# A change to a kernel

A Trainium2 kernel in Tile. Each change is traced through the code before it is run; then its result is given, and at the end why.

## The inputs

From the reference program:

~~~python
kernel_name = 'mk_macaron_d1_jaxref_r8_ac37a9'
_drawn_inputs = setup_inputs
def setup_inputs(seed: int=0):
    np.random.seed(seed)
    _w = jnp.asarray
    def _L0_attn_setup():
        import jax, jax.numpy as jnp
        import numpy as np
        D_MODEL = 128
        NUM_HEADS = 16
        D_K = D_MODEL // NUM_HEADS
        BATCH, SEQ = (2, 256)
        key = jax.random.key(seed)
        k = jax.random.split(key, 5)
        std = np.sqrt(2.0 / (D_MODEL + D_MODEL)).astype(np.float32)
        return {'x': jax.random.normal(k[0], (BATCH, SEQ, D_MODEL), dtype=jnp.float32), 'WQ': jax.random.normal(k[1], (D_MODEL, D_MODEL), dtype=jnp.float32) * std, 'WK': jax.random.normal(k[2], (D_MODEL, D_MODEL), dtype=jnp.float32) * std, 'WV': jax.random.normal(k[3], (D_MODEL, D_MODEL), dtype=jnp.float32) * std, 'WO': jax.random.normal(k[4], (D_MODEL, D_MODEL), dtype=jnp.float32) * std}
    _L0_attn_in = _L0_attn_setup()
    def _L0_ffn_setup():
        import jax, jax.numpy as jnp
        import numpy as np
        B, T, D, H, E, TOPK = (2, 256, 128, 256, 8, 2)
        key = jax.random.key(seed)
        ks = jax.random.split(key, 5)
        s_in = 1.0 / np.sqrt(D)
        s_hid = 1.0 / np.sqrt(H)
        return {'x': jax.random.normal(ks[0], (B, T, D), dtype=jnp.float32), 'gate_w': jax.random.normal(ks[1], (E, D), dtype=jnp.float32) * s_in, 'w1': jax.random.normal(ks[2], (E, H, D), dtype=jnp.float32) * s_in, 'w2': jax.random.normal(ks[3], (E, D, H), dtype=jnp.float32) * s_hid, 'w3': jax.random.normal(ks[4], (E, H, D), dtype=jnp.float32) * s_in}
    _L0_ffn_in = _L0_ffn_setup()
    _d = {'L0_attn_x': _L0_attn_in['x'], 'L0_attn_WQ': _L0_attn_in['WQ'], 'L0_attn_WK': _L0_attn_in['WK'], 'L0_attn_WV': _L0_attn_in['WV'], 'L0_attn_WO': _L0_attn_in['WO'], 'L0_ffn_gate_w': _L0_ffn_in['gate_w'], 'L0_ffn_w1': _L0_ffn_in['w1'], 'L0_ffn_w2': _L0_ffn_in['w2'], 'L0_ffn_w3': _L0_ffn_in['w3']}
    _x0 = _d['L0_attn_x']
    _d['L0_attn_x'] = jax.random.normal(jax.random.fold_in(jax.random.key(seed), 1), (16, 256, 128), dtype=_x0.dtype)
    del _x0
    return _d
def setup_inputs(seed=0):
    import zlib
    import numpy as np
    out = dict(_drawn_inputs(seed))
    spreads = {}
    factors = {}
    for name, (base, spread) in spreads.items():
        noise = np.random.default_rng([zlib.crc32(name.encode()), seed]).standard_normal(out[name].shape)
        drawn = base * np.exp(spread * noise) if base else spread * noise
        out[name] = jnp.asarray(drawn.astype(out[name].dtype))
    for name, factor in factors.items():
        out[name] = (out[name] * factor).astype(out[name].dtype)
    return out
~~~

## The kernel

This version passes the check below.

~~~python
import itertools
from contextlib import ExitStack
import concourse.bass as bass
import concourse.tile as tile
from concourse import mybir
from concourse.bass import ts
from concourse.masks import make_identity
from concourse._compat import with_exitstack
FP = mybir.dt.float32
BF = mybir.dt.bfloat16
I32 = mybir.dt.int32
AF = mybir.ActivationFunctionType
ALU = mybir.AluOpType
AX = mybir.AxisListType
PSUM = bass.MemoryType.PSUM
P = 128
NB, SEQ, D = 16, 256, 128
NH, DK = 16, 8
NE, NHID = 8, 256
NHC = NHID // P
NG = NH // 4
SET = (0, 0, 0, 1)
AT = (0, DK + 1, 2 * (DK + 1), 0)
BLK = 512
NBLK = NB * SEQ // BLK
TPB = BLK // P
NT = NB * SEQ // P
EPS = 1e-5
NHALF = 2
HBLK = NBLK // NHALF
HT = NT // NHALF
JG = 3
NJG = 13
NJ = JG * NJG
MASKED = -1e30
@with_exitstack
def macaron_kernel(
    ctx: ExitStack,
    tc: tile.TileContext,
    x: bass.AP,
    wq: bass.AP,
    wk: bass.AP,
    wv: bass.AP,
    wo: bass.AP,
    gate_w: bass.AP,
    w1: bass.AP,
    w3: bass.AP,
    w2: bass.AP,
    out: bass.AP,
):
    nc = tc.nc
    const = ctx.enter_context(tc.tile_pool(name="const", bufs=1))
    xpool = ctx.enter_context(tc.tile_pool(name="xpool", bufs=1))
    tpool = ctx.enter_context(tc.tile_pool(name="tpool", bufs=2))
    work = ctx.enter_context(tc.tile_pool(name="work", bufs=2))
    small = ctx.enter_context(tc.tile_pool(name="small", bufs=3))
    xs = []
    for t in range(NBLK):
        xs.append(xpool.tile([P, TPB, D], FP, tag=f"x{t}", name=f"x{t}"))
    def load_x(h):
        for t in range(h * HBLK, (h + 1) * HBLK):
            nc.sync.dma_start(
                out=xs[t], in_=x[ts(t, BLK), :].rearrange("(c p) d -> p c d", p=P)
            )
    sorted_x = [tc.dram_tile([NJ * P, D], FP, name=f"sorted_x{h}") for h in range(NHALF)]
    sorted_y = [tc.dram_tile([NJ * P, D], FP, name=f"sorted_y{h}") for h in range(NHALF)]
    zeros = const.tile([P, NJG * D], FP)
    nc.vector.memset(zeros, 0.0)
    def clear(h):
        rows = sorted_x[h].rearrange("(p c) d -> p (c d)", p=P)
        for n in range(JG):
            nc.sync.dma_start(out=rows[:, ts(n, NJG * D)], in_=zeros)
    gw_sb = const.tile([D, NE], FP)
    nc.scalar.dma_start(out=gw_sb, in_=gate_w)
    load_x(0)
    clear(0)
    load_x(1)
    w13_sb = const.tile([D, NE, 2, NHID], FP)
    w2_sb = const.tile([P, NHC, NE, D], FP)
    w13_f = w13_sb.rearrange("d e w h -> d (e w h)")
    w2_f = w2_sb.rearrange("p c e d -> p (c e d)")
    for n, w in enumerate((w1, w3)):
        nc.sync.dma_start(out=w13_sb[:, :, n, :], in_=w.rearrange("d (e h) -> d e h", h=NHID))
    nc.sync.dma_start(out=w2_sb, in_=w2)
    clear(1)
    wq_in = const.tile([D, NG, 4, 32], FP)
    wk_in = const.tile([D, NG, 4, 32], FP)
    wv_sb = const.tile([D, D], FP)
    wo_sb = const.tile([D, D], FP)
    nc.sync.dma_start(out=wq_in.rearrange("d g i c -> d (g i c)"), in_=wq)
    nc.sync.dma_start(out=wk_in.rearrange("d g i c -> d (g i c)"), in_=wk)
    nc.sync.dma_start(out=wv_sb, in_=wv)
    nc.sync.dma_start(out=wo_sb, in_=wo)
    ident = const.tile([P, P], FP)
    make_identity(nc, ident)
    ident_b = const.tile([P, P], BF)
    nc.vector.tensor_copy(ident_b, ident)
    mask_f = const.tile([P, P], FP)
    nc.gpsimd.memset(mask_f, 0.0)
    nc.gpsimd.affine_select(
        out=mask_f,
        in_=mask_f,
        compare_op=ALU.is_ge,
        fill=MASKED,
        base=0,
        pattern=[[-1, P]],
        channel_multiplier=1,
    )
    mask_two = const.tile([P, 2, P], BF)
    for i in range(2):
        nc.vector.tensor_copy(mask_two[:, i, :], mask_f)
    mask_qk = mask_two.rearrange("p i c -> p (i c)")
    rows4 = ident.rearrange("p (i c) -> p i c", c=32)
    own4 = const.tile([P, 4], FP)
    k_bias = const.tile([P, 2], FP)
    nc.vector.tensor_reduce(own4, rows4[:, :, DK : 3 * (DK + 1) : DK + 1], AX.X, ALU.add)
    nc.vector.tensor_reduce(k_bias[:, 0:1], own4, AX.X, ALU.add, negate=True)
    nc.vector.tensor_reduce(k_bias[:, 1:2], ident[:, DK::32], AX.X, ALU.add, negate=True)
    q_own = const.tile([P, NG], FP)
    for j in range(NG):
        nc.vector.tensor_reduce(own4, rows4[:, :, AT[j] : AT[j] + DK], AX.X, ALU.add)
        nc.vector.tensor_reduce(q_own[:, j : j + 1], own4, AX.X, ALU.add)
    neg_half = const.tile([P, TPB], FP)
    nc.gpsimd.memset(neg_half, -0.5)
    rank = const.tile([P, HT, NE], FP)
    for e in range(NE):
        nc.gpsimd.memset(rank[:, :, e], float(NE - e))
    ones_b = const.tile([P, P], BF)
    nc.vector.memset(ones_b, 1.0)
    before_f = const.tile([P, P], FP)
    nc.gpsimd.memset(before_f, 1.0)
    nc.gpsimd.affine_select(
        out=before_f,
        in_=before_f,
        compare_op=ALU.is_gt,
        fill=0.0,
        base=0,
        pattern=[[1, P]],
        channel_multiplier=-1,
    )
    before_b = const.tile([P, P], BF)
    nc.vector.tensor_copy(before_b, before_f)
    zero8 = const.tile([P, NE], FP)
    nc.vector.memset(zero8, 0.0)
    scans = []
    for i in range(2):
        sc = const.tile([P, NE + HT, NE], FP, tag=f"scan{i}", name=f"scan{i}")
        nc.vector.memset(sc, 0.0)
        scans.append(sc)
    jgrid_i = const.tile([1, NJG * 4, NE], I32)
    nc.gpsimd.iota(
        jgrid_i, pattern=[[JG, NJG], [1, 4], [0, NE]], base=0, channel_multiplier=0
    )
    jgrid = const.tile([1, NJG * 4, NE], FP)
    nc.vector.tensor_copy(jgrid, jgrid_i)
    logits = const.tile([P, NT, NE], FP)
    def moments(t):
        return finished(moments_in_steps(t))
    def finished(steps):
        while True:
            try:
                next(steps)
            except StopIteration as e:
                return e.value
    def moments_in_steps(t):
        xt = xs[t]
        st = small.tile([P, TPB, 6], FP, tag="bnst", name="st")
        mv = small.tile([P, TPB, 2], FP, tag="bnmv", name="mv")
        for c in range(TPB):
            if c == TPB // 2:
                yield
            nc.vector.bn_stats(st[:, c, :], xt[:, c, :])
            nc.vector.bn_aggr(mv[:, c, :], st[:, c, :])
        ve = small.tile([P, TPB], FP, tag="ve", name="ve")
        nc.vector.tensor_scalar(ve, mv[:, :, 1], EPS, None, ALU.add)
        rstd = small.tile([P, TPB], FP, tag="rstd", name="rstd")
        nc.gpsimd.tensor_tensor(rstd, ve, neg_half, ALU.pow)
        return mv, rstd
    def normed_by(t, mv, rstd):
        xn = xpool.tile([P, TPB, D], FP, tag=f"xn{t}", name=f"xn{t}")
        for c in range(TPB):
            nc.vector.tensor_scalar(
                xn[:, c, :],
                xs[t][:, c, :],
                mv[:, c, 0:1],
                rstd[:, c : c + 1],
                ALU.subtract,
                ALU.mult,
            )
        return xn
    def norm_in_steps(t):
        mv, rstd = yield from moments_in_steps(t)
        yield
        return normed_by(t, mv, rstd)
    def transposed(t, xn, ps):
        pt = ps.tile([P, BLK], FP, tag="misc", name="pt")
        for c in range(TPB):
            nc.tensor.transpose(pt[:, ts(c, P)], xn[:, c, :], ident)
        xnT = tpool.tile([D, BLK], FP, tag=f"xnT{t % 2}", name=f"xnT{t}")
        nc.scalar.copy(xnT, pt)
        return xnT
    def gate_logits(t, xnT, ps):
        pl = ps.tile([P, TPB, NE], FP, tag="misc", name="pl")
        for c in range(TPB):
            nc.tensor.matmul(
                out=pl[:, c, :], lhsT=xnT[:, ts(c, P)], rhs=gw_sb, start=True, stop=True
            )
        nc.vector.tensor_copy(logits[:, ts(t, TPB), :], pl)
    def route(h, ps):
        return finished(route_in_steps(h, ps))
    def route_in_steps(h, ps):
        full = [P, HT, NE]
        lg = logits[:, ts(h, HT), :]
        def new(name, shape=full, dt=FP, bufs=2):
            return work.tile(shape, dt, tag=f"g_{name}", name=name, bufs=bufs)
        def over(v):
            return v.unsqueeze(2).to_broadcast(full)
        def first_max(v, n):
            m = new(f"m{n}", [P, HT])
            nc.vector.tensor_reduce(m, v, AX.X, ALU.max)
            r = new(f"r{n}")
            nc.vector.tensor_tensor(r, v, over(m), ALU.is_equal)
            nc.vector.tensor_tensor(r, r, rank, ALU.mult)
            rm = new(f"rm{n}", [P, HT])
            nc.vector.tensor_reduce(rm, r, AX.X, ALU.max)
            hot = new(f"hot{n}")
            nc.vector.tensor_tensor(hot, r, over(rm), ALU.is_equal)
            return m, hot
        m1, hot1 = first_max(lg, 1)
        yield
        rest = new("rest")
        nc.vector.scalar_tensor_tensor(rest, hot1, -3.0e38, lg, ALU.mult, ALU.add)
        m2, hot2 = first_max(rest, 2)
        yield
        both = new("both", full, BF)
        nc.vector.tensor_tensor(both, hot1, hot2, ALU.add)
        bf = both.rearrange("p t e -> p (t e)")
        pc = ps.tile([P, HT, NE], FP, tag="misc", name="pc")
        nc.tensor.matmul(
            out=pc.rearrange("p t e -> p (t e)"), lhsT=ones_b, rhs=bf, start=True, stop=True
        )
        pos = ps.tile([P, HT, NE], FP, tag="misc", name="pos")
        nc.tensor.matmul(
            out=pos.rearrange("p t e -> p (t e)"), lhsT=before_b, rhs=bf, start=True, stop=True
        )
        yield
        src = scans[0]
        nc.vector.tensor_copy(src[:, NE:, :], pc)
        for n in range(4):
            dst = scans[(n + 1) % 2]
            s = 1 << n
            nc.vector.tensor_tensor(
                dst[:, NE:, :], src[:, NE:, :], src[:, NE - s : NE - s + HT, :], ALU.add
            )
            src = dst
        yield
        count = src[:, NE + HT - 1, :]
        ci = new("ci", [P, NE], I32)
        nc.vector.tensor_scalar(ci, count, float(P - 1), None, ALU.add)
        nc.vector.tensor_scalar(ci, ci, 7, None, ALU.arith_shift_right)
        nt = new("nt", [P, NE])
        nc.vector.tensor_copy(nt, ci)
        upto = new("upto", [P, NE])
        nc.vector.tensor_tensor_scan(upto, nt, zero8, 0.0, ALU.add, ALU.add)
        base = new("base", [P, NE])
        nc.vector.tensor_tensor(base, upto, nt, ALU.subtract)
        row = new("row")
        nc.vector.scalar_tensor_tensor(
            row,
            base.unsqueeze(1).to_broadcast(full),
            float(P),
            src[:, NE - 1 : NE - 1 + HT, :],
            ALU.mult,
            ALU.add,
        )
        nc.vector.tensor_tensor(row, row, pos, ALU.add)
        yield
        rows = new("rows", [P, 2, HT])
        pick = new("pick")
        for n, hot in enumerate((hot1, hot2)):
            nc.vector.tensor_tensor(pick, hot, row, ALU.mult)
            nc.vector.tensor_reduce(rows[:, n, :], pick, AX.X, ALU.add)
        rowi = new("rowi", [P, 2, HT], I32)
        nc.vector.tensor_copy(rowi, rows)
        yield
        past = new("past", [1, NJG * 4, NE])
        nc.vector.tensor_tensor(
            past, jgrid, upto[0:1, :].unsqueeze(1).to_broadcast([1, NJG * 4, NE]), ALU.is_ge
        )
        ej = new("ej", [1, NJG * 4])
        nc.vector.tensor_reduce(ej, past, AX.X, ALU.add)
        eji = new("eji", [1, NJG * 4], I32)
        nc.vector.tensor_scalar(eji, ej, float(NE - 1), None, ALU.min)
        d = new("d", [P, HT])
        nc.vector.tensor_tensor(d, m2, m1, ALU.subtract)
        ex = new("ex", [P, HT])
        nc.scalar.activation(ex, d, AF.Exp)
        den = new("den", [P, HT])
        nc.vector.tensor_scalar(den, ex, 2.0, 2.0, ALU.mult, ALU.add)
        c = new("c", [P, 2, HT])
        nc.vector.reciprocal(c[:, 0, :], den)
        nc.vector.tensor_tensor(c[:, 1, :], ex, c[:, 0, :], ALU.mult)
        return rowi, eji, c
    def scatter(h, xns, rowi):
        key = f"scatter{h}{groups[h]}"
        groups[h] += 1
        for t in range(HT):
            for n in range(2):
                i = nc.gpsimd.indirect_dma_start(
                    out=sorted_x[h],
                    out_offset=bass.IndirectOffsetOnAxis(ap=rowi[:, n, t : t + 1], axis=0),
                    in_=xns[t // TPB][:, t % TPB, :],
                    in_offset=None,
                )
                apart(i, key)
                yield
    groups = [0] * NHALF
    def apart(i, key):
        tc.declare_no_dep(i.ins, group=key, reason="rows of their own")
        tc.add_to_no_dep_group(key, i.ins)
    def experts(h, eji, ps_x, ps_h, ps_t, ps_y):
        loaded, xTs, hs, gs, gTs, es = {}, {}, {}, {}, {}, {}
        ys = {}
        def load(g):
            xg = work.tile([P, JG, D], FP, tag="xg", name="xg", bufs=3)
            nc.sync.dma_start(
                out=xg, in_=sorted_x[h][ts(g, JG * P), :].rearrange("(c p) d -> p c d", p=P)
            )
            loaded[g] = xg
        def turn(g):
            px = ps_x.tile([P, JG, P], FP, tag="x", name="px")
            xg = loaded.pop(g)
            for c in range(JG):
                nc.tensor.transpose(px[:, c, :], xg[:, c, :], ident)
            xT = work.tile([D, JG, P], FP, tag="xgT", name="xgT", bufs=2)
            nc.scalar.copy(xT, px)
            xTs[g] = xT
            _, es[g] = nc.values_load_multi_w_load_instructions(
                eji[0:1, 4 * g : 4 * g + JG],
                engines=[mybir.EngineType.PE],
                min_val=0,
                max_val=NE - 1,
                skip_runtime_bounds_check_because="the values are held within the experts",
            )
        def hidden(j):
            g, c = divmod(j, JG)
            ph = ps_h.tile([P, 2, NHID], FP, tag="h", name="ph")
            nc.tensor.matmul(
                out=ph.rearrange("p w h -> p (w h)"),
                lhsT=xTs[g][:, c, :],
                rhs=w13_f[:, bass.ds(es[g][c] * (2 * NHID), 2 * NHID)],
                start=True,
                stop=True,
            )
            gt = work.tile([P, NHID], FP, tag="gt", name="gt", bufs=4)
            nc.scalar.activation(gt, ph[:, 0, :], AF.Silu)
            gs[j] = gt
            return ph
        def gated(j, ph):
            nc.vector.tensor_tensor(gs[j], gs[j], ph[:, 1, :], ALU.mult)
        def flip(j):
            pt = ps_t.tile([P, NHC, P], FP, tag="t", name="pgt")
            gt = gs.pop(j)
            for hc in range(NHC):
                nc.tensor.transpose(pt[:, hc, :], gt[:, ts(hc, P)], ident)
            gT = work.tile([P, NHC, P], FP, tag="gT", name="gT", bufs=3)
            nc.vector.tensor_copy(gT, pt)
            gTs[j] = gT
            return gT
        def project(j):
            g, c = divmod(j, JG)
            if c == 0:
                ys[g] = ps_y.tile([P, JG, D], FP, tag="y", name="py")
            gT = gTs.pop(j)
            for hc in range(NHC):
                nc.tensor.matmul(
                    out=ys[g][:, c, :],
                    lhsT=gT[:, hc, :],
                    rhs=w2_f[:, bass.ds(es[g][c] * D + hc * (NE * D), D)],
                    start=(hc == 0),
                    stop=(hc == NHC - 1),
                )
            if c == JG - 1:
                yg = work.tile([P, JG, D], FP, tag="yg", name="yg", bufs=3)
                nc.scalar.copy(yg, ys.pop(g))
                nc.sync.dma_start(
                    out=sorted_y[h][ts(g, JG * P), :].rearrange("(c p) d -> p c d", p=P), in_=yg
                )
        load(0)
        load(1)
        turn(0)
        for j in range(NJ + 3):
            ph = hidden(j) if j < NJ else None
            if j < NJ and j % JG == 0:
                g = j // JG
                if g + 2 < NJG:
                    load(g + 2)
                if g + 1 < NJG:
                    turn(g + 1)
            gT = flip(j - 2) if 0 <= j - 2 < NJ else None
            if ph is not None:
                gated(j, ph)
            if 0 <= j - 3:
                project(j - 3)
            yield gT
    def combine(h, rowi, c, after_block):
        late = []
        def add():
            t, n, yt = late.pop(0)
            b, k = divmod(t, TPB)
            xt = xs[h * HBLK + b]
            nc.vector.scalar_tensor_tensor(
                xt[:, k, :], yt, c[:, n, t : t + 1], xt[:, k, :], ALU.mult, ALU.add
            )
            if k == TPB - 1 and n == 1:
                after_block(h * HBLK + b)
        for t in range(HT):
            for n in range(2):
                yt = work.tile([P, D], FP, tag="yt", name="yt", bufs=8)
                nc.gpsimd.indirect_dma_start(
                    out=yt,
                    out_offset=None,
                    in_=sorted_y[h],
                    in_offset=bass.IndirectOffsetOnAxis(ap=rowi[:, n, t : t + 1], axis=0),
                )
                late.append((t, n, yt))
                if len(late) > 4:
                    add()
                yield
        while late:
            add()
    tick = const.tile([P, 1], FP)
    def step_after(result, transfers):
        nc.gpsimd.tensor_copy(tick, result)
        next(transfers, None)
    def ffn(routes, beside, between=lambda: None):
        with (
            tc.tile_pool(name="ps_x", bufs=2, space=PSUM) as ps_x,
            tc.tile_pool(name="ps_h", bufs=2, space=PSUM) as ps_h,
            tc.tile_pool(name="ps_t", bufs=2, space=PSUM) as ps_t,
            tc.tile_pool(name="ps_y", bufs=2, space=PSUM) as ps_y,
        ):
            for h, (_, eji, _) in enumerate(routes):
                with tc.manual_schedule(
                    engines={
                        mybir.EngineType.PE,
                        mybir.EngineType.Pool,
                        mybir.EngineType.DVE,
                        mybir.EngineType.Activation,
                    }
                ):
                    for j, gT in enumerate(experts(h, eji, ps_x, ps_h, ps_t, ps_y)):
                        if gT is not None:
                            step_after(gT[:, 0, 0:1], beside[h])
                        if h == 0 and j == 4:
                            between()
                for _ in beside[h]:
                    pass
    def attention(transfers):
        with (
            tc.tile_pool(name="ps_s", bufs=1, space=PSUM) as ps_s,
            tc.tile_pool(name="ps_o", bufs=1, space=PSUM) as ps_o,
            tc.tile_pool(name="ps_m", bufs=2, space=PSUM) as ps_m,
        ):
            NP = NH // 2
            normed, ahead, xns, routes = {}, {}, [], []
            qps, kps, qms = {}, {}, {}
            moves = [transfers]
            def ready(t):
                ahead[t] = yield from norm_in_steps(t)
                yield
            def project(b):
                if b % 2 == 0:
                    normed[b // 2] = transposed(b // 2, ahead[b // 2], ps_m)
                    yield
                xT = normed[b // 2][:, ts(b % 2, SEQ)]
                va = vaugs[b % 3]
                pv = ps_m.tile([P, 2, D], FP, tag="misc", name="pv")
                for kt in range(2):
                    nc.tensor.matmul(
                        out=pv[:, kt, :], lhsT=xT[:, ts(kt, P)], rhs=wv_sb, start=True, stop=True
                    )
                va6 = va.rearrange("p k (j m i) c -> p (k j) m i c", j=2, m=2)
                pv6 = pv.rearrange("p k (j m i c) -> p (k j) m i c", j=2, m=2, i=4)
                for m in range(2):
                    nc.scalar.copy(va6[:, :, m, :, 16 * m : 16 * m + DK], pv6[:, :, m, :, :])
                yield
                qp = qps[b] = work.tile([P, NG, SEQ], FP, tag="qp", name="qp", bufs=3)
                kp = kps[b] = work.tile([P, 2, SEQ], FP, tag="kp", name="kp", bufs=3)
                for w_sb, to in zip(placed, (qp, kp)):
                    pp = ps_m.tile([P, 2, SEQ], FP, tag="misc", name="pp")
                    for i in range(2):
                        nc.tensor.matmul(
                            out=pp[:, i, :], lhsT=w_sb[:, i, :], rhs=xT, start=True, stop=True
                        )
                    if to is qp:
                        for j in range(NG):
                            nc.scalar.activation(
                                qp[:, j, :], pp[:, SET[j], :], AF.Copy, scale=q_own[:, j : j + 1]
                            )
                    else:
                        for i in range(2):
                            nc.scalar.activation(
                                kp[:, i, :], pp[:, i, :], AF.Identity, bias=k_bias[:, i : i + 1]
                            )
                    yield
            def first_scores(b, p, s):
                j, i0 = p // 2, 2 * (p % 2)
                qp, kp = qps[b], kps[b]
                for to, q, k in ((slice(0, 256), 1, slice(0, 256)), (slice(256, 384), 0, slice(0, 128))):
                    for u in range(2):
                        r = slice(32 * (i0 + u), 32 * (i0 + u) + 32)
                        nc.tensor.matmul(
                            out=s[u][:, to],
                            lhsT=qp[r, j, ts(q, P)],
                            rhs=kp[r, SET[j], k],
                            start=(q == 1),
                            stop=False,
                        )
                    yield
            def second_scores(b, p, s):
                j, i0 = p // 2, 2 * (p % 2)
                qm, kp = qms[b], kps[b]
                for to, k, q in ((slice(0, 128), 1, slice(128, 256)), (slice(128, 384), 0, slice(0, 256))):
                    for u in range(2):
                        r = slice(32 * (i0 + u), 32 * (i0 + u) + 32)
                        nc.tensor.matmul(
                            out=s[:, u, to],
                            lhsT=kp[r, SET[j], ts(k, P)],
                            rhs=qm[r, j, q],
                            start=True,
                            stop=True,
                        )
                    yield
            def maxima(b, p, s):
                j, i0 = p // 2, 2 * (p % 2)
                for u in range(2):
                    nc.tensor.matmul(
                        out=s[u][:, 128:384], lhsT=ident_b, rhs=mask_qk, start=False, stop=True
                    )
                for u in range(2):
                    nc.vector.tensor_reduce(
                        tops[b % 2][:, j, i0 + u, :],
                        s[u][:, 0:384].rearrange("p (n k) -> p n k", k=P),
                        AX.X,
                        ALU.max,
                    )
            def weights(s):
                pT = work.tile([P, 2, 384], FP, tag="pT", name="pT", bufs=5)
                nc.scalar.activation(pT, s[:, :, 0:384], AF.Exp, scale=DK**-0.5)
                for u in range(2):
                    nc.gpsimd.affine_select(
                        out=pT[:, u, 0:256].rearrange("p (n q) -> p n q", q=P),
                        in_=pT[:, u, 0:256].rearrange("p (n q) -> p n q", q=P),
                        compare_op=ALU.is_ge,
                        fill=0.0,
                        base=0,
                        pattern=[[0, 2], [1, P]],
                        channel_multiplier=-1,
                    )
                next(moves[0], None)
                return pT
            def scores(b, p):
                s2 = ps_s.tile([P, 2, 512], FP, tag="w", name="sw") if b >= 0 else None
                s1 = None
                if b + 1 < NB:
                    s1 = [ps_s.tile([P, 512], FP, tag="m", name="sm", bufs=3) for _ in range(2)]
                one = first_scores(b + 1, p ^ 1, s1) if s1 is not None else iter(())
                two = second_scores(b, p, s2) if s2 is not None else iter(())
                for _ in range(2):
                    next(one, None)
                    next(two, None)
                if s1 is not None:
                    maxima(b + 1, p ^ 1, s1)
                return weights(s2) if s2 is not None else None
            def gather_tops(b, jj):
                m, top = mpads[b % 2], tops[b % 2]
                for jx in (2 * jj, 2 * jj + 1):
                    at = AT[jx] + DK
                    nc.vector.tensor_tensor(
                        m[:, 1, jx, :, at], top[:, jx, :, 0], top[:, jx, :, 1], ALU.max
                    )
                    nc.vector.tensor_copy(m[:, 0, jx, :, at], top[:, jx, :, 2])
            def fold(b, jj):
                m = mpads[b % 2]
                if jj == 0:
                    qms[b] = work.tile([P, NG, SEQ], FP, tag="qm", name="qm")
                pm = ps_m.tile([P, 2, SEQ], FP, tag="misc", name="pm")
                for i in range(2):
                    for q in range(2):
                        nc.tensor.transpose(
                            pm[:, i, ts(q, P)],
                            m[:, q, 2 * jj + i, :, :].rearrange("p i c -> p (i c)"),
                            ident,
                        )
                nc.vector.tensor_tensor(
                    qms[b][:, ts(jj, 2), :], qps[b][:, ts(jj, 2), :], pm, ALU.add
                )
            def values(b, j, pTs, o):
                va = vaugs[b % 3]
                for kt, at, q in ((0, slice(128, 384), slice(0, 256)), (1, slice(0, 128), slice(128, 256))):
                    for i in range(4):
                        nc.tensor.matmul(
                            out=o[32 * i : 32 * i + 32, j // 2, q],
                            lhsT=va[:, kt, 4 * j + i, :],
                            rhs=pTs[i // 2][:, i % 2, at],
                            start=(j % 2 == 0 and kt == 0),
                            stop=(j % 2 == 1 and kt == 1),
                        )
            def finish(b, o):
                oT = work.tile([P, 2, SEQ], FP, tag="oT", name="oT")
                nc.scalar.copy(oT, o)
                yield
                pq = ps_m.tile([P, 2, 2, P], FP, tag="misc", name="pq")
                for q in range(2):
                    for jj in range(2):
                        nc.tensor.transpose(pq[:, q, jj, :], oT[:, jj, ts(q, P)], ident)
                heads = pq.rearrange("p q j (i m c) -> p (q j) i m c", i=4, m=2)
                rc = small.tile([P, 4, 4, 2], FP, tag="rc", name="rc")
                nc.vector.reciprocal(rc, heads[:, :, :, :, DK])
                on = work.tile([P, 2, D], FP, tag="on", name="on")
                on6 = on.rearrange("p q (j m i c) -> p (q j) m i c", j=2, m=2, i=4)
                for m in range(2):
                    nc.vector.tensor_tensor(
                        on6[:, :, m, :, :],
                        heads[:, :, :, m, 0:DK],
                        rc[:, :, :, m].unsqueeze(3).to_broadcast([P, 4, 4, DK]),
                        ALU.mult,
                    )
                yield
                pt = ps_m.tile([D, SEQ], FP, tag="misc", name="pt_o")
                for q in range(2):
                    nc.tensor.transpose(pt[:, ts(q, P)], on[:, q, :], ident)
                onT = work.tile([D, SEQ], FP, tag="onT", name="onT")
                nc.scalar.copy(onT, pt)
                yield
                po = ps_m.tile([P, 2, D], FP, tag="misc", name="po")
                for q in range(2):
                    nc.tensor.matmul(
                        out=po[:, q, :], lhsT=onT[:, ts(q, P)], rhs=wo_sb, start=True, stop=True
                    )
                xb = xs[b // 2][:, ts(b % 2, 2), :]
                nc.vector.tensor_tensor(xb, xb, po, ALU.add)
                if b % 2:
                    t = b // 2
                    yield
                    xn = yield from norm_in_steps(t)
                    yield
                    xnT = transposed(t, xn, ps_m)
                    yield
                    gate_logits(t, xnT, ps_m)
                    xns.append(xn)
                    if t % HBLK == HBLK - 1:
                        yield
                        h = t // HBLK
                        routes.append((yield from route_in_steps(h, ps_m)))
                        moves[0] = itertools.chain(
                            moves[0], scatter(h, xns[h * HBLK :], routes[h][0])
                        )
            finished(ready(0))
            for b in range(2):
                finished(project(b))
            finished(ready(1))
            for p in range(NP):
                scores(-1, p)
            gather_tops(0, 0)
            fold(0, 0)
            before, late, last = None, iter(()), None
            for b in range(NB):
                coming = project(b + 2) if b + 2 < NB else iter(())
                if b % 2 and b + 3 < NB:
                    coming = itertools.chain(coming, ready((b + 3) // 2))
                o = None
                pTs = []
                for p in range(NP):
                    pTs.append(scores(b, p))
                    if p == 0 and last is not None:
                        values(b - 1, NG - 1, *last)
                        ending = finish(b - 1, last[1])
                        next(ending)
                        late = itertools.chain(late, ending)
                    next(coming, None)
                    if p == 0:
                        gather_tops(b, 1)
                    if p == 1:
                        fold(b, 1)
                    if p == 4 and b + 1 < NB:
                        gather_tops(b + 1, 0)
                    if p == 5 and b + 1 < NB:
                        fold(b + 1, 0)
                    next(late, None)
                    if p and p % 2 == 0:
                        if o is None:
                            o = ps_o.tile([P, 2, SEQ], FP, tag="o", name="o")
                        values(b, p // 2 - 1, pTs[p - 2 : p], o)
                for _ in coming:
                    pass
                last = (pTs[NP - 2 :], o)
            values(NB - 1, NG - 1, *last)
            late = itertools.chain(late, finish(NB - 1, last[1]))
            for _ in late:
                pass
            return routes, moves[0]
    routes, moves = [], []
    with (
        tc.tile_pool(name="ps_first", bufs=4, space=PSUM) as ps,
        tc.manual_schedule(
            engines={
                mybir.EngineType.PE,
                mybir.EngineType.DVE,
                mybir.EngineType.Activation,
            }
        ),
    ):
        for h in range(NHALF):
            blocks = range(h * HBLK, (h + 1) * HBLK)
            xns, xnTs = [], []
            at = moments(blocks[0])
            for t in blocks:
                following = moments(t + 1) if t + 1 in blocks else None
                xns.append(normed_by(t, *at))
                xnTs.append(transposed(t, xns[-1], ps))
                if t > blocks[0]:
                    gate_logits(t - 1, xnTs[-2], ps)
                at = following
                if h == 1:
                    for _ in range(2 * HT // HBLK):
                        next(moves[0], None)
            gate_logits(blocks[-1], xnTs[-1], ps)
            routes.append(route(h, ps))
            moves.append(scatter(h, xns, routes[h][0]))
    placed, mpads, tops, vaugs = [], [], [], []
    def prepare():
        for w_in in (wq_in, wk_in):
            w_sb = const.tile([D, 2, 4, 32], FP, tag=f"w_placed{len(placed)}", name="w_placed")
            nc.gpsimd.memset(w_sb, 0.0)
            for j in range(NG):
                nc.gpsimd.tensor_copy(
                    w_sb[:, SET[j], :, AT[j] : AT[j] + DK], w_in[:, j, :, 0:DK]
                )
            placed.append(w_sb.rearrange("d s i c -> d s (i c)"))
        for i in range(2):
            mp = const.tile([P, 2, NG, 4, 32], FP, tag=f"mpad{i}", name=f"mpad{i}")
            nc.gpsimd.memset(mp, 0.0)
            mpads.append(mp)
            tops.append(const.tile([P, NG, 4, 3], FP, tag=f"top{i}", name=f"top{i}"))
        for i in range(3):
            va = const.tile([P, 2, NH, 32], FP, tag=f"vaug{i}", name=f"vaug{i}")
            nc.gpsimd.memset(va, 0.0)
            va6 = va.rearrange("p k (j m i) c -> p (k j) m i c", j=2, m=2)
            for m in range(2):
                nc.gpsimd.memset(va6[:, :, m, :, 16 * m + DK], 1.0)
            vaugs.append(va)
    def back(h, routes, after_block):
        return combine(h, routes[h][0], routes[h][2], after_block)
    def store(t):
        nc.sync.dma_start(
            out=out[ts(t, BLK), :].rearrange("(c p) d -> p c d", p=P), in_=xs[t]
        )
    none = lambda t: None
    ffn(routes, (moves[1], back(0, routes, none)), prepare)
    with tc.manual_schedule(
        engines={
            mybir.EngineType.PE,
            mybir.EngineType.Pool,
            mybir.EngineType.DVE,
            mybir.EngineType.Activation,
        }
    ):
        routes, left = attention(back(1, routes, none))
    ffn(routes, (left, back(0, routes, store)))
    for _ in back(1, routes, store):
        pass
def kernel(**inputs):
    import numpy as np
    import concourse.bacc as bacc
    from concourse.bass_utils import run_bass_kernel_spmd
    def given(name):
        return np.asarray(inputs[f"L0_{name}"])
    def heads(w):
        padded = np.zeros((D, NH, 32), w.dtype)
        padded[:, :, :DK] = w.reshape(D, NH, DK)
        return padded.reshape(D, NH * 32)
    laid = {
        "x": given("attn_x").reshape(NB * SEQ, D),
        "wq": heads(given("attn_WQ")),
        "wk": heads(given("attn_WK")),
        "wv": given("attn_WV"),
        "wo": given("attn_WO"),
        "gate_w": given("ffn_gate_w").T,
        "w1": given("ffn_w1").transpose(2, 0, 1).reshape(D, NE * NHID),
        "w3": given("ffn_w3").transpose(2, 0, 1).reshape(D, NE * NHID),
        "w2": given("ffn_w2").transpose(2, 0, 1).reshape(NHC, P, NE, D).transpose(1, 0, 2, 3),
    }
    nc = bacc.Bacc("TRN2", target_bir_lowering=False, num_devices=1)
    arrays, args = {}, []
    for name, a in laid.items():
        a = np.ascontiguousarray(a)
        arrays[f"in_{name}"] = a
        args.append(
            nc.dram_tensor(f"in_{name}", a.shape, mybir.dt.from_np(a.dtype), kind="ExternalInput").ap()
        )
    args.append(nc.dram_tensor("out_y", (NB * SEQ, D), FP, kind="ExternalOutput").ap())
    with tile.TileContext(nc) as tc:
        macaron_kernel(tc, *args)
    r = run_bass_kernel_spmd(nc, [arrays], core_ids=[0])
    return r.results[0]["out_y"].reshape(NB, SEQ, D)
~~~

## The check

Each version is built for the chip and then run in the instruction-level simulator with its race detector on. The run must end, and the outputs must be finite and agree with the reference within bounds. A version can fail by a data race, a semaphore race, a deadlock, NaN or inf, wrong values, a read of memory that it has not written, or a refusal by the build. The simulator fills memory that was never written with NaN and refuses most reads of bytes that still belong to an earlier tile. Tile gives a tile its slot at its first write; tiles of one tag take their slots in the order in which the code first writes them, while other ready work may be reordered; a deadlock over slots is found when the kernel is built.

## Change 1, to the kernel above

~~~diff
--- before.py
+++ after.py
@@ -177,8 +177,12 @@
         nc.gpsimd.tensor_tensor(rstd, ve, neg_half, ALU.pow)
         return mv, rstd
     def normed_by(t, mv, rstd):
+        return finished(normed_in_steps(t, mv, rstd))
+    def normed_in_steps(t, mv, rstd):
         xn = xpool.tile([P, TPB, D], FP, tag=f"xn{t}", name=f"xn{t}")
         for c in range(TPB):
+            if c == TPB // 2:
+                yield
             nc.vector.tensor_scalar(
                 xn[:, c, :],
                 xs[t][:, c, :],
@@ -191,7 +195,7 @@
     def norm_in_steps(t):
         mv, rstd = yield from moments_in_steps(t)
         yield
-        return normed_by(t, mv, rstd)
+        return (yield from normed_in_steps(t, mv, rstd))
     def transposed(t, xn, ps):
         pt = ps.tile([P, BLK], FP, tag="misc", name="pt")
         for c in range(TPB):
@@ -243,9 +247,11 @@
         nc.tensor.matmul(
             out=pos.rearrange("p t e -> p (t e)"), lhsT=before_b, rhs=bf, start=True, stop=True
         )
-        yield
         src = scans[0]
         nc.vector.tensor_copy(src[:, NE:, :], pc)
+        place = new("place")
+        nc.vector.tensor_copy(place, pos)
+        yield
         for n in range(4):
             dst = scans[(n + 1) % 2]
             s = 1 << n
@@ -273,7 +279,7 @@
             ALU.mult,
             ALU.add,
         )
-        nc.vector.tensor_tensor(row, row, pos, ALU.add)
+        nc.vector.tensor_tensor(row, row, place, ALU.add)
         yield
         rows = new("rows", [P, 2, HT])
         pick = new("pick")
@@ -433,6 +439,10 @@
     def step_after(result, transfers):
         nc.gpsimd.tensor_copy(tick, result)
         next(transfers, None)
+    def every_other(transfers):
+        for _ in transfers:
+            yield
+            yield
     def ffn(routes, beside, between=lambda: None):
         with (
             tc.tile_pool(name="ps_x", bufs=2, space=PSUM) as ps_x,
@@ -465,7 +475,8 @@
             NP = NH // 2
             normed, ahead, xns, routes = {}, {}, [], []
             qps, kps, qms = {}, {}, {}
-            moves = [transfers]
+            moves = [every_other(transfers)]
+            routing = [False]
             def ready(t):
                 ahead[t] = yield from norm_in_steps(t)
                 yield
@@ -474,6 +485,20 @@
                     normed[b // 2] = transposed(b // 2, ahead[b // 2], ps_m)
                     yield
                 xT = normed[b // 2][:, ts(b % 2, SEQ)]
+                qp = qps[b] = work.tile([P, NG, SEQ], FP, tag="qp", name="qp", bufs=3)
+                kp = kps[b] = work.tile([P, 2, SEQ], FP, tag="kp", name="kp", bufs=3)
+                def columns(w_sb, i, pp):
+                    nc.tensor.matmul(out=pp, lhsT=w_sb[:, i, :], rhs=xT, start=True, stop=True)
+                def queries(i):
+                    pp = ps_m.tile([P, SEQ], FP, tag="misc", name="ppq")
+                    columns(placed[0], i, pp)
+                    for j in range(NG):
+                        if SET[j] == i:
+                            nc.scalar.activation(
+                                qp[:, j, :], pp, AF.Copy, scale=q_own[:, j : j + 1]
+                            )
+                queries(0)
+                yield
                 va = vaugs[b % 3]
                 pv = ps_m.tile([P, 2, D], FP, tag="misc", name="pv")
                 for kt in range(2):
@@ -485,25 +510,15 @@
                 for m in range(2):
                     nc.scalar.copy(va6[:, :, m, :, 16 * m : 16 * m + DK], pv6[:, :, m, :, :])
                 yield
-                qp = qps[b] = work.tile([P, NG, SEQ], FP, tag="qp", name="qp", bufs=3)
-                kp = kps[b] = work.tile([P, 2, SEQ], FP, tag="kp", name="kp", bufs=3)
-                for w_sb, to in zip(placed, (qp, kp)):
-                    pp = ps_m.tile([P, 2, SEQ], FP, tag="misc", name="pp")
-                    for i in range(2):
-                        nc.tensor.matmul(
-                            out=pp[:, i, :], lhsT=w_sb[:, i, :], rhs=xT, start=True, stop=True
-                        )
-                    if to is qp:
-                        for j in range(NG):
-                            nc.scalar.activation(
-                                qp[:, j, :], pp[:, SET[j], :], AF.Copy, scale=q_own[:, j : j + 1]
-                            )
-                    else:
-                        for i in range(2):
-                            nc.scalar.activation(
-                                kp[:, i, :], pp[:, i, :], AF.Identity, bias=k_bias[:, i : i + 1]
-                            )
-                    yield
+                queries(1)
+                pp = ps_m.tile([P, 2, SEQ], FP, tag="misc", name="ppk")
+                for i in range(2):
+                    columns(placed[1], i, pp[:, i, :])
+                for i in range(2):
+                    nc.scalar.activation(
+                        kp[:, i, :], pp[:, i, :], AF.Identity, bias=k_bias[:, i : i + 1]
+                    )
+                yield
             def first_scores(b, p, s):
                 j, i0 = p // 2, 2 * (p % 2)
                 qp, kp = qps[b], kps[b]
@@ -558,7 +573,6 @@
                         pattern=[[0, 2], [1, P]],
                         channel_multiplier=-1,
                     )
-                next(moves[0], None)
                 return pT
             def scores(b, p):
                 s2 = ps_s.tile([P, 2, 512], FP, tag="w", name="sw") if b >= 0 else None
@@ -575,12 +589,15 @@
                 return weights(s2) if s2 is not None else None
             def gather_tops(b, jj):
                 m, top = mpads[b % 2], tops[b % 2]
-                for jx in (2 * jj, 2 * jj + 1):
-                    at = AT[jx] + DK
-                    nc.vector.tensor_tensor(
-                        m[:, 1, jx, :, at], top[:, jx, :, 0], top[:, jx, :, 1], ALU.max
-                    )
-                    nc.vector.tensor_copy(m[:, 0, jx, :, at], top[:, jx, :, 2])
+                first = 2 * jj * P + AT[2 * jj] + DK
+                apart_by = P + AT[2 * jj + 1] - AT[2 * jj]
+                flat = m.rearrange("p q j i c -> p q (j i c)")
+                def cols(q):
+                    both = flat[:, q, first : first + 2 * apart_by]
+                    return both.rearrange("p (j c) -> p j c", c=apart_by)[:, :, 0:97:32]
+                g = slice(2 * jj, 2 * jj + 2)
+                nc.vector.tensor_tensor(cols(1), top[:, g, :, 0], top[:, g, :, 1], ALU.max)
+                nc.vector.tensor_copy(cols(0), top[:, g, :, 2])
             def fold(b, jj):
                 m = mpads[b % 2]
                 if jj == 0:
@@ -651,54 +668,67 @@
                     gate_logits(t, xnT, ps_m)
                     xns.append(xn)
                     if t % HBLK == HBLK - 1:
+                        routing[0] = True
                         yield
                         h = t // HBLK
                         routes.append((yield from route_in_steps(h, ps_m)))
+                        routing[0] = False
                         moves[0] = itertools.chain(
                             moves[0], scatter(h, xns[h * HBLK :], routes[h][0])
                         )
             finished(ready(0))
             for b in range(2):
                 finished(project(b))
-            finished(ready(1))
+            coming_block = ready(1)
+            for _ in range(2):
+                next(coming_block)
             for p in range(NP):
                 scores(-1, p)
             gather_tops(0, 0)
             fold(0, 0)
-            before, late, last = None, iter(()), None
+            PROJECT = ((3, 5, 6, 7), (1, 3, 7))
+            BLOCK = ((0, 1), (3, 7))
+            ENDED = ((2, 3, 4, 6, 7), (2, 3, 4))
+            OLDER = ((), (0, 1, 5, 6))
+            ended, older, last = iter(()), iter(()), None
             for b in range(NB):
+                odd = b % 2
                 coming = project(b + 2) if b + 2 < NB else iter(())
-                if b % 2 and b + 3 < NB:
-                    coming = itertools.chain(coming, ready((b + 3) // 2))
+                if odd and b + 3 < NB:
+                    coming_block = ready((b + 3) // 2)
                 o = None
                 pTs = []
                 for p in range(NP):
                     pTs.append(scores(b, p))
-                    if p == 0 and last is not None:
-                        values(b - 1, NG - 1, *last)
-                        ending = finish(b - 1, last[1])
-                        next(ending)
-                        late = itertools.chain(late, ending)
-                    next(coming, None)
+                    next(moves[0], None)
                     if p == 0:
                         gather_tops(b, 1)
+                        if last is not None:
+                            values(b - 1, NG - 1, *last)
+                            older = itertools.chain(older, ended)
+                            ended = finish(b - 1, last[1])
+                            next(ended)
                     if p == 1:
                         fold(b, 1)
                     if p == 4 and b + 1 < NB:
                         gather_tops(b + 1, 0)
                     if p == 5 and b + 1 < NB:
                         fold(b + 1, 0)
-                    next(late, None)
+                    if p in ENDED[odd]:
+                        next(ended, None)
+                    if p in OLDER[odd] or routing[0]:
+                        next(older, None)
+                    if p in PROJECT[odd]:
+                        next(coming, None)
+                    if p in BLOCK[odd]:
+                        next(coming_block, None)
                     if p and p % 2 == 0:
                         if o is None:
                             o = ps_o.tile([P, 2, SEQ], FP, tag="o", name="o")
                         values(b, p // 2 - 1, pTs[p - 2 : p], o)
-                for _ in coming:
-                    pass
                 last = (pTs[NP - 2 :], o)
             values(NB - 1, NG - 1, *last)
-            late = itertools.chain(late, finish(NB - 1, last[1]))
-            for _ in late:
+            for _ in itertools.chain(older, ended, finish(NB - 1, last[1])):
                 pass
             return routes, moves[0]
     routes, moves = [], []
~~~

### Trace

**Step 1. The diff, hunk by hunk.**
- `normed_in_steps`: a yield at `c == 2` between the two halves of tile `xn{t}` (xpool, one slot per tag).
- `norm_in_steps`: delegates to it, so it yields once more.
- Route: the yield after the matmuls goes; `pos` is copied to a new SBUF tile `place` (tag `g_place`, [128,16,8], 2 slots), and the later add reads `place`.
- `every_other`: spreads the transfers over twice as many calls. `routing` is a new flag.
- `project`: queries first, in two `ppq` tiles [128,256], then values, then the second query set with keys (`ppk`).
- `weights`: loses its `next(moves[0], None)`, which moves into the main loop.
- `gather_tops`: four instructions become two over a flattened view of `mpads`.
- Main loop: tables `PROJECT`, `BLOCK`, `ENDED` and `OLDER` place the steps; the draining `for _ in coming` goes.

**Step 2. Does `project` finish without the drain?** For even b its yields follow the transpose, `queries(0)`, the values and the keys: four calls reach all the work. `PROJECT[0]` = (3,5,6,7) gives four. For odd b there is no transpose, so three; `PROJECT[1]` = (1,3,7) gives three. project(b+2) is therefore written by p=7 of iteration b. Its first reader is `first_scores(b + 2, ...)` in iteration b+1. The counts match exactly, at b=0, b=7 and b=13 (project(15), three calls).

**Step 3. Is `ahead[t]` set before `transposed(b // 2, ahead[b // 2], ps_m)`?** `ready` now yields after half the moments, after the moments, after half the norm, and after setting `ahead`: four calls. For t=1 two are made before the loop, and `BLOCK[0]` = (0,1) gives two at b=0; project(2) starts at p=3. For t=2: b=1 at p=3,7, b=2 at p=0,1, and project(4) starts at b=2, p=3. Last: ready(7) at b=11 and 12, project(14) at b=12, p=3. At b=13, `b + 3 < NB` is false and the exhausted generator returns None. Every key exists in time.

**Step 4. Does the slower combine still update `xs[4..7]` before `ready` reads them?** This would give stale values if the order flipped. Transfer n runs at call 2n-1, eight calls per b. Adds trail by four, so block 4's eighth add is in transfer 12, call 23, b=2 p=6. ready(4) starts at b=5 p=3. Block 5: transfer 20, call 39, b=4; ready(5) at b=7. Block 6: transfer 28, call 55, b=6; ready(6) at b=9. Block 7: the final `while late: add()` at call 65, b=8 p=0; ready(7) at b=11. All four are traced earlier, so the dependency tracking orders them.

**Step 5. Does `finish` complete?** Even batch: oT, pq, pt_o, po, four calls. It starts in an odd iteration: one at p=0 plus `ENDED[1]` three; the fourth performs the add to `xb`. Odd batch: yields follow oT, on, onT, add, two in moments/norm boundary, one inside the norm, xn, transpose; the tenth call runs `gate_logits` and ends. One plus `ENDED[0]` five makes six, then `OLDER[1]` four makes ten. Exact. The chain passes over the exhausted finish of the even batch in the same call.

**Step 6. Routing of half 0.** finish(7): six calls at b=8, then b=9 p=0,1,5,6; the tenth sets `routing[0] = True` and yields. p=7 is call 11. At b=10 the flag allows p=0..5, calls 12 to 17. The route has six yields, so call 17 appends the route and installs the scatter. Scatter then has one step per p: two at b=10, eight each at b=11,12,13, and six at b=14 ends its 32. `xns` is sliced at b=10 when it holds blocks 0..3, because finish(9) appends only at b=11. Half 1 is drained after the loop and its scatter is returned as `left`, consumed beside half 0's experts.

**Step 7. Can PSUM slots lock?** `misc` has two slots. A fault needs a tile whose last reader is traced after the first write of the tile two later. `ppq`, `pv`, `ppk`, `pm`, `pq`, `pt_o`, `po`, `pl` are all read within the step that fills them. `pc` and `pos` formerly spanned a yield; now `nc.vector.tensor_copy(place, pos)` closes them in the same step, which matters because finish(9) and project interleave there. `o`: one slot; iteration b first writes it at p=2, and the old one is copied to `oT` by `next(ended)` at p=0. Banks: 2+3+1+2 = 8.

**Step 8. SBUF slots held across yields.** `xnT{t%2}` has two slots. Project t'+2 takes one at iteration 2t'+2 p=3 and is last read at 2t'+3 p=7; finish t' takes the other at 2t'+3 p=5; project t'+4 comes at 2t'+6. No overlap of three. `mv` and `rstd`: ready spans odd p=3 to even p=1, the finish norm even p=6 to odd p=1, with three slots. `qp`: slot of b+2 was b-1's, whose last read is `fold(b-1, 1)`. `kp` of b-1 ends at iteration b-1. `vaugs[(b+2)%3]` is the buffer of b-1, last read by `values(b - 1, ...)` at p=0; the copies come at p=3 or p=6, after it. `xn{t}` from ready is read by project's transpose before finish writes its successor.

**Step 9. `gather_tops` indices.** jj=0: first = 8, apart_by = 128+9 = 137; slice 8:282. Columns 8,40,72,104 and 145,177,209,241. The old ones for jx=1 are 128+17 = 145 and on by 32. Same. jj=1: first = 256+18+8 = 282, apart_by = 128-18 = 110; slice 282:502, within 512. Second group at 392 = 384+8. Index 96 lies below 110. The operands are [128,2,4] on both sides, steps staying in the partition, all starting at partition 0. Readiness: `gather_tops(b + 1, 0)` at p=4 needs heads with j 0,1, written at p=0..3. Moving the p=0 call ahead of `values` touches no shared bytes.

**Step 10. Operands and space.** `place` is a VectorE read of fp32 PSUM into SBUF, one PSUM input. The row add then has two SBUF inputs. `qp` columns with SET 0 come from `queries(0)`, j=3 from `queries(1)`; all four are written. Each `ppq` matmul uses start and stop, so no accumulation depends on older bits. Space grows by 1 KiB; a rough total near 195 KiB leaves more than 10 KiB below the usable size in the Trainium skill's SBUF page.

**Step 11. Pool neighbours.** The gather now follows the affine selects from the loop instead of `weights`. `yt` has eight slots and `late` holds at most five, each add traced before the slot is reused. `c` and `rowi` of half 1 are last read by call 65, before route half 1 after the loop reuses them.

**Step 12. Weighing.** No fault remains. The riskiest access is ready(t) reading `xs[4..7]` behind the halved transfers; the call counts against `if odd and b + 3 < NB:` close it with margin. The step tables match generator lengths exactly. The forecast is a pass.

Verdict before the run: it passes the check (chance of passing: 91 in 100).

### Result

The version passed the check. It also gave the right result on a Trainium2 chip.

## Why change 1 passed

A near version deadlocked:

~~~text
DeadlockException: Deadlock detected!
Tile pq_5586 (needed by I-5587, InstMatmult from kernel.py::632) is waiting for a slot of tag 'misc' of pool 'ps_m' (bufs=2); all of that tag's slots are held by pc_5561, pos_5563.
If the tiles on a line above must be live at the same time, raise bufs= for their tag or give some of them another tag.
  line 832, in kernel: with tile.TileContext(nc) as tc:
~~~

From that version to this one:

~~~diff
--- before.py
+++ after.py
@@ -248,7 +248,9 @@
             out=pos.rearrange("p t e -> p (t e)"), lhsT=before_b, rhs=bf, start=True, stop=True
         )
-        yield
         src = scans[0]
         nc.vector.tensor_copy(src[:, NE:, :], pc)
+        place = new("place")
+        nc.vector.tensor_copy(place, pos)
+        yield
         for n in range(4):
             dst = scans[(n + 1) % 2]
@@ -278,5 +280,5 @@
             ALU.add,
         )
-        nc.vector.tensor_tensor(row, row, pos, ALU.add)
+        nc.vector.tensor_tensor(row, row, place, ALU.add)
         yield
         rows = new("rows", [P, 2, HT])
~~~

The tightest place is tag `misc` of pool `ps_m`, with `bufs=2`, while half 0's route shares batch 10 with `finish(9)`. By recount, call 13 of `finish(7)`, its third route step, falls at b=10, p=1 and issues the `pc` and `pos` matmuls. At p=2, `if p in ENDED[odd]: next(ended, None)` stands before the `older` step and asks for `pq`.

In the near version the `yield` came directly after those matmuls. `pc` was read only in the next route step, and `pos` one step later still, in `nc.vector.tensor_tensor(row, row, pos, ALU.add)`. Both slots were therefore held when `pq` was wanted, and PE and DVE keep written order under `manual_schedule`. The message names exactly this: `pq_5586` waits, and the slots are held by `pc_5561`, `pos_5563`.

Here `nc.vector.tensor_copy(place, pos)` joins the copy of `pc` ahead of the `yield`, and the row add reads `place`, so both slots are free by p=2. The deciding rule, from the message and the code, is that a third tile of a two-slot tag cannot be written until an earlier one's last use, read or write, has finished.

The passing kernel also held both tiles across yields. Its single `late` chain put the matmuls at b=9, p=2 and the reads at p=3 and p=4, where no other `misc` tile was requested before `fold` at p=5.

The trace in hindsight. The forecast was right. Step 7 decided it: it named `nc.vector.tensor_copy(place, pos)` as what closes the slot risk and named `finish(9)` as the work that interleaves there, which is the very tile owner in the near version's message. Step 6's call counts (11 at b=9, p=7; 12 to 17 at b=10, p=0 to 5) recount correctly and place the collision. The counts in steps 2 to 5 and the columns in step 9 recount too. Step 10's total is an estimate without printed terms; a sum of the tiles gives about 194 KiB, so its margin holds. The passed check settles the slots at the build and the generator schedules in the simulator; the separate chip run gave the right result.

To carry over. When generator steps sharing a small PSUM tag are rescheduled, list which tiles stay unread across each `yield` and which step of another generator asks for that tag before their last reader is issued.
